# A change to a kernel

A Trainium2 kernel in raw Bass. Each change is traced through the code before it is run; then its result is given, and at the end why.

## The inputs

From the reference program:

~~~python
kernel_name = 'mk_hybrid_d1_jaxref_r8_fc5d6f'
~~~

The reference program's inputs, by name, type and shape:

~~~text
L0_attn_a_x: float32 [1, 2048, 128]
L0_attn_a_adaptive_scale: float32 [16]
L0_attn_a_Wq: float32 [1024, 128]
L0_attn_a_bq: float32 [1024]
L0_attn_a_Wk: float32 [1024, 128]
L0_attn_a_bk: float32 [1024]
L0_attn_a_Wv: float32 [1024, 128]
L0_attn_a_bv: float32 [1024]
L0_attn_a_Wo: float32 [128, 1024]
L0_attn_a_bo: float32 [128]
L0_attn_a_gamma: float32 [128]
L0_attn_a_beta: float32 [128]
L0_attn_b_w_aq: float32 [128, 8, 128]
L0_attn_b_w_ak: float32 [128, 8, 128]
L0_attn_b_w_av: float32 [128, 8, 128]
L0_attn_b_w_ao: float32 [8, 128, 128]
L0_ffn_W1: float32 [128, 512]
L0_ffn_b1: float32 [512]
L0_ffn_W2: float32 [512, 128]
L0_ffn_b2: float32 [128]
~~~

## The kernel

This version passes the check below. Parts that the changes do not touch are left out, as marked.

~~~python
from contextlib import ExitStack
import numpy as np
import concourse.bass as bass
from concourse import mybir
F32 = mybir.dt.float32
F32R = mybir.dt.float32r
F16 = mybir.dt.float16
BF16 = mybir.dt.bfloat16
ALU = mybir.AluOpType
ACT = mybir.ActivationFunctionType
X_AXIS = mybir.AxisListType.X
P = 128
T = 2048
D = 128
TILES = T // P
BLK = 512
BLOCKS = T // BLK
BT = BLK // P
EPS = 1e-5
HA, DA = 16, 64
SCALE_A = DA ** -0.5
ITER_A = HA // 2
UNITS_A = 2 * BLOCKS
STEPS_A = TILES // 2
G_A = UNITS_A * STEPS_A
SLOTS_A = 4
# ... lines 27 to 34 stand in the diff
V2_AT = V1_AT + DA
V3_AT = V2_AT + DA
VCOL = V3_AT + DA
HB, DB = 8, 128
VB = DB + 1
# ... lines 40 to 51 left out
def ring_items_a(ul, step, first, last):
    hs, qb = divmod(ul, BLOCKS)
    items = []
    has_next = not (last and ul == UNITS_A - 1)
    if has_next:
        at = [0, 3, 5, 7, 10, 12, 14, 16, 16]
        items += [("max", i) for i in range(at[step], at[step + 1])]
    if ((ul - 1) % UNITS_A) // BLOCKS == 1 and not (first and ul == 0):
        items += [("turned",)] if step == 3 else [("output",)] if step == 4 else []
    if not (last and hs == 1) and qb < 3 and step in HEAD_STEPS:
        part = HEAD_STEPS.index(step)
        items += [("project", 2 * qb + part)] if qb < 2 else [("values", part)]
    if has_next and step == STEPS_A - 1:
        items += [("rows",)]
    return items
def after_a(ul, step, delay, first, last):
    at = ul * STEPS_A + step - delay
    if at < 0:
        return ()
    before = ring_items_a(at // STEPS_A, at % STEPS_A, first, last)
    return next((item for item in before if item[0] in ("project", "values")), ())
# ... lines 73 to 79 left out
    hs, qb = divmod(ul, BLOCKS)
# ... lines 81 to 100 left out
    hs, qb = divmod(ul, BLOCKS)
    return (hs + (target < qb)) * BLOCKS + target
def count_items(items_of, units, steps_of, last=False):
    return sum(len(items_of(ul, s, False, last)) for ul in range(units) for s in range(steps_of(ul)))
RING_A = count_items(ring_items_a, UNITS_A, lambda ul: STEPS_A)
RING_B = count_items(ring_items_b, UNITS_B, lambda ul: steps_b(ul % BLOCKS))
RING_A_LAST = count_items(ring_items_a, UNITS_A, lambda ul: STEPS_A, last=True)
assert RING_A % 2 == 0 and RING_B % 2 == 0
LEAD_A = BLOCKS + 2 + 16 + 1
LEAD_B = 2 * BLOCKS + BLOCKS + (BT + 1) + (2 * BT + 1) + 1
SKIP = 2
END_A = LEAD_A - SKIP + (ITER_A - 1) * RING_A + RING_A_LAST + 2
def build(nc, x, adaptive_scale, Wq, bq, Wk, bk, Wv, bv, Wo, bo, gamma, beta,
          w_aq, w_ak, w_av, w_ao, W1, b1, W2, b2, rope_cos, rope_sin, out):
    ctx = ExitStack()
    with ctx:
        def sb(name, shape, dt=F32):
            return ctx.enter_context(nc.sbuf_tensor(name, shape, dt))
        def pb(name, shape):
            return ctx.enter_context(nc.psum_tensor(name, shape, F32))
        def sem(name):
            return ctx.enter_context(nc.semaphore(name))
        X = sb("X", [P, TILES, D])
        XN = sb("XN", [P, TILES, D])
        XNT = sb("XNT", [P, T])
        VP = sb("VP", [P, 2, TILES, VCOL], BF16)
        PAB = sb("PAB", [P, 2 * TILES * VB])
        RAW = sb("RAW", [P, 4 * HA * DA])
# ... lines 129 to 135 stand in the diff
        SHARED = sb("SHARED", [P, max(HA * WCOL + 8 * D + T, 2 * T + HB * D)])
        W1s = sb("W1s", [P, INTER])
        W2s = sb("W2s", [P, CH, D])
        ident = sb("ident", [P, P])
        rowmask = sb("rowmask", [AUX, BT, P])
# ... lines 141 to 155 left out
        KH = [sb(f"KH{i}", [P, T], F32R) for i in range(2)]
        KL = [sb(f"KL{i}", [P, T], F32R) for i in range(2)]
        QH = [sb(f"QH{i}", [P, T], F32R) for i in range(2)]
        QL = [sb(f"QL{i}", [P, T], F32R) for i in range(2)]
        ident_r = sb("ident_r", [P, P], F32R)
        later_keys = sb("later_keys", [P, P], F32R)
        later_keys_t = sb("later_keys_t", [P, P], F32R)
        ones_r = sb("ones_r", [AUX, P], F32R)
        MROW = sb("MROW", [AUX, 2, BLK], F32R)
        wqk_raw = RAW[:, 0:HA * P].rearrange("p (h c) -> p h c", c=P)
# ... lines 166 to 172 stand in the diff
        COS = SHARED[:, 0:T]
        SIN = SHARED[:, T:2 * T]
        WAO = SHARED[:, 2 * T:2 * T + HB * D].rearrange("p (h c) -> p h c", c=D)
        WQKB = RAW[:, 0:HB * 2 * DB].rearrange("p (h a c) -> p h a c", a=2, c=DB)
        WVB = RAW[:, HB * 2 * DB:HB * 3 * DB].rearrange("p (h c) -> p h c", c=DB)
        half_ab = SLOTS_A * BLK
        PA = PAB[:, 0:half_ab].bitcast(F16).rearrange("p (s q) -> p s q", s=SLOTS_A)
        PB = PAB[:, half_ab:2 * half_ab].bitcast(F16).rearrange("p (s q) -> p s q", s=SLOTS_A)
# ... lines 181 to 187 left out
        mask_raw = F[:, 0, 0:2 * P].rearrange("p (a c) -> p a c", a=2)
        ST = [pb(f"ST{i}", [P, 2 * BLK]) for i in range(2)]
        RING = [pb(f"RING{i}", [P, BLK]) for i in range(2)]
        OO = pb("OO", [P, 2 * BLK])
        O = [OO[:, 0:BLK], OO[:, BLK:2 * BLK]]
        QUARTER = [ST[i // 2][:, (i % 2) * BLK:(i % 2 + 1) * BLK] for i in range(4)]
        SB = [QUARTER[0], QUARTER[1]]
        OB = [(O[0], QUARTER[2]), (O[1], QUARTER[3])]
        x_in = [sem(f"x_in{b}") for b in range(BLOCKS)]
        w_in = sem("w_in")
# ... lines 198 to 209 left out
        xn_ready = sem("xn_ready")
        xnt_put = sem("xnt_put")
        xnt_ready = sem("xnt_ready")
        wt_put = sem("wt_put")
# ... lines 214 to 220 stand in the diff
        v_rest = sem("v_rest")
        v_ready = sem("v_ready")
        a2_ready = sem("a2_ready")
        xbo = sem("xbo")
# ... lines 225 to 232 left out
        def phase(n):
            s = Phase()
            s.wst_ready = sem(f"wst_ready_{n}")
            s.ring_put = sem(f"ring_put_{n}")
            s.ring_taken = sem(f"ring_taken_{n}")
            s.rope_summed = sem(f"rope_summed_{n}")
            s.high_ready = sem(f"high_ready_{n}")
            s.operands_ready = sem(f"operands_ready_{n}")
            s.max_ready = sem(f"max_ready_{n}")
            s.scores = sem(f"scores_{n}")
# ... lines 243 to 248 left out
        sa, sbb = phase("a"), phase("b")
        def wait(eng, s, value):
            if not isinstance(value, int) or value > 0:
                eng.wait_ge(s, value)
        block = ctx.enter_context(nc.Block())
        @block.sync
        def _(sp):
            xin = x[0].rearrange("(t p) c -> p t c", p=P)
            for b in range(BLOCKS):
                sp.dma_start(X[:, b * BT:(b + 1) * BT, :], xin[:, b * BT:(b + 1) * BT, :]).then_inc(x_in[b], 16)
            sp.dma_start(wqk_raw[0:DA, :, :], Wq.rearrange("(h d) c -> d h c", d=DA)).then_inc(w_in, 16)
# ... lines 260 to 266 stand in the diff
                         ).then_inc(vw_in, 16)
            for dst, src in ((bo_b, bo), (gamma_b, gamma), (beta_b, beta), (b2_b, b2)):
                sp.dma_start(dst[:, :], src.partition_broadcast(P)).then_inc(c_in, 16)
            sp.dma_start(b1c[:, :], b1.rearrange("(j p) -> p j", p=P), allow_slow_non_contiguous=True
                         ).then_inc(fw_in, 16)
            sp.dma_start(W1s[:, :], W1).then_inc(fw_in, 16)
            sp.dma_start(W2s[:, :, :], W2.rearrange("(j p) n -> p j n", p=P)).then_inc(fw_in, 16)
            wait(sp, wt_put, 8)
# ... lines 275 to 280 stand in the diff
            sp.dma_start(WAO, w_ao.rearrange("h d m -> d h m")).then_inc(bweights, 16)
            oout = out[0].rearrange("(t p) c -> p t c", p=P)
            for b in range(BLOCKS):
                wait(sp, x_ready, BLOCKS + b + 1)
                sp.dma_start(oout[:, b * BT:(b + 1) * BT, :], X[:, b * BT:(b + 1) * BT, :]).then_inc(out_done, 16)
            wait(sp, out_done, 16 * BLOCKS)
        @block.gpsimd
        def _(pool):
            tick = [0]
            def link(ins):
                tick[0] += 1
                ins.then_inc(pchain, 1)
                pool.wait_ge(pchain, tick[0])
            link(pool.memset(ident[:, :], 0.0))
            pool.affine_select(out=ident[:, :], in_=ident[:, :], compare_op=ALU.not_equal, fill=1.0, base=0,
                               pattern=[[-1, P]], channel_multiplier=1).then_inc(consts, 1)
            link(pool.memset(mask_raw, 0.0))
# ... lines 298 to 301 left out
            link(pool.memset(rowmask[:, :, :], 0.0))
            for half in range(2):
# ... lines 304 to 306 left out
                if half == 0:
                    link(ins)
            ins.then_inc(consts, 1)
            for i in range(2):
                pool.memset(QH[i][0:DA, :].bitcast(F32), 0.0)
# ... lines 312 to 326 stand in the diff
                pool.wait_ge(v_high, 2 * index + 1)
                pool.tensor_tensor(vf, vf, vp[:, :, V1_AT:V2_AT], ALU.subtract).then_inc(v_rest, 1)
            def values_third(hs, half, index):
                vp = VP[:, hs, half * 8:half * 8 + 8, :]
                vf = VF[:, half, :].rearrange("p (t c) -> p t c", c=DA)
                pool.wait_ge(v_high, 2 * index + 2)
                pool.tensor_tensor(vp[:, :, V3_AT:VCOL], vf, vp[:, :, V2_AT:V3_AT], ALU.subtract
                                   ).then_inc(v_ready, 1)
            def p_low(step, g):
                pool.wait_ge(sa.exps, g + 1)
                wait(pool, sa.pv, g - SLOTS_A + 1)
# ... lines 338 to 345 stand in the diff
            pool.wait_ge(c_in, 64)
            pool.wait_ge(xnt_put, BLOCKS)
            pool.tensor_tensor(XN[:, :, :], XN[:, :, :], bo_b[:, :].unsqueeze(1).broadcast_to((P, TILES, D)),
                               ALU.add).then_inc(xbo, 1)
            pool.tensor_tensor(X[:, :, :], X[:, :, :], beta_b[:, :].unsqueeze(1).broadcast_to((P, TILES, D)),
                               ALU.add).then_inc(xbo, 1)
            def turn_a(it, first=False, last=False):
                for ul in range(UNITS_A):
                    hs, qb = divmod(ul, BLOCKS)
                    head = it * 2 + hs + 1
                    if qb == 0 and not (last and hs == 1):
                        pool.tensor_copy(WST[:, 1 - hs, 0:WCOL], WQK[:, bass.ds(head, 1), :].rearrange(
# ... lines 358 to 366 stand in the diff
                        if step not in LOW_BY_DVE:
                            p_low(step, it * G_A + ul * STEPS_A + step)
            turn_a(0, first=True)
            with pool.Fori(1, ITER_A - 1) as it:
                turn_a(it)
            turn_a(ITER_A - 1, last=True)
            for b in range(BLOCKS):
                pool.wait_ge(y_applied, b + 1)
                y = XN[:, b * BT:(b + 1) * BT, :]
                pool.tensor_tensor(y, y, gamma_b[:, :].unsqueeze(1).broadcast_to((P, BT, D)), ALU.mult
                                   ).then_inc(y_ready, 1)
            pool.wait_ge(bweights, 16 * 6)
            def stage_b(par, head):
                pool.tensor_copy(WST[:, par, 0:2 * DB], WQKB[:, bass.ds(head, 1), :, :].rearrange(
                    "p z a c -> p (z a c)"))
                pool.tensor_copy(WST[:, par, 2 * DB:3 * DB], WVB[:, bass.ds(head, 1), :].rearrange(
                    "p z c -> p (z c)")).then_inc(sbb.wst_ready, 1)
            stage_b(0, 0)
            def rope_sum_b(j, item):
                pool.wait_ge(sbb.ring_taken, item + 1)
                s = j % 2
                pool.tensor_tensor(F[:, s, :], F[:, s, :], SWAP[:, s, :], ALU.add).then_inc(sbb.rope_summed, 1)
            def low_b(hs, j, index):
                q = slice(j // 2 * BLK, (j // 2 + 1) * BLK)
                high, low = ((QH, QL), (KH, KL))[j % 2]
                pool.wait_ge(sbb.high_ready, index + 1)
                pool.tensor_tensor(low[hs][:, q], F[:, j % 2, :], high[hs][:, q].bitcast(F32),
                                   ALU.subtract).then_inc(sbb.operands_ready, 1)
# ... lines 395 to 401 left out
            def heads_b(it, first=False, last=False):
                k = SKIP if first else 0
                for ul in range(UNITS_B):
                    hs, qb = divmod(ul, BLOCKS)
                    head = it * 2 + hs + 1
                    if qb == 0 and not (last and hs == 1):
                        stage_b(1 - hs, head)
                    for step in range(steps_b(qb)):
                        for item in ring_items_b(ul, step, first, last):
                            if item[0] == "project":
                                rope_sum_b(item[1], LEAD_B - SKIP + it * RING_B + k)
                                low_b(1 - hs, item[1], head * 2 * BLOCKS + item[1])
                            k += 1
            heads_b(0, first=True)
            with pool.Fori(1, ITER_B - 1) as it:
                heads_b(it)
            heads_b(ITER_B - 1, last=True)
        @block.scalar
        def _(act):
            def deviations(n):
                act.wait_ge(var_ready, n + 1)
                slot = n % SLOTS_LN
                act.activation(std[:, slot, :], meanvar[:, slot, :, 1], ACT.Sqrt, bias=eps[:, :]
                               ).then_inc(std_ready, 1)
            def transposed_block(n, bank):
                act.wait_ge(xnt_put, n + 1)
                b = n % BLOCKS
                act.activation(XNT[:, b * BLK:(b + 1) * BLK], bank, ACT.Copy).then_inc(xnt_ready, 1)
# ... lines 430 to 459 stand in the diff
                act.wait_ge(sa.ring_taken, item + 1)
                act.activation(vp[:, :, V1_AT:V2_AT], vf, ACT.Copy).then_inc(v_high, 1)
            def values_second(hs, half, index):
                act.wait_ge(v_rest, index + 1)
# ... lines 464 to 470 stand in the diff
            def low_taken(g, ul, step, it):
                before = ul * STEPS_A + step - 2
                if isinstance(it, int) and it * G_A + before < 0:
                    return
                by_dve = before % STEPS_A in LOW_BY_DVE
                s, per_unit = (p_low_dve, len(LOW_BY_DVE)) if by_dve else (p_low_pool, STEPS_A - len(LOW_BY_DVE))
                units, at = divmod(before, STEPS_A)
                count = units * per_unit + sum((i in LOW_BY_DVE) == by_dve for i in range(at + 1))
                act.wait_ge(s, it * (UNITS_A * per_unit) + count)
            def exps_a(it, first=False, last=False):
                k = SKIP if first else 0
                numbers = {}
                for ul in range(UNITS_A):
                    hs, qb = divmod(ul, BLOCKS)
                    for step in range(STEPS_A):
                        g = it * G_A + ul * STEPS_A + step
                        low_taken(g, ul, step, it)
                        act.wait_ge(sa.scores, g + 1)
                        act.activation(PR[:, step % 2, :], ST[step % 2][:, :], ACT.Exp, bias=lift[:, :])
                        wait(act, sa.pv, g - SLOTS_A + 1)
# ... lines 491 to 506 stand in the diff
            with act.Fori(1, ITER_A - 1) as it:
                exps_a(it)
            exps_a(ITER_A - 1, last=True)
            def relus(r, b):
                for j in range(CH):
                    n = (r * BLOCKS + b) * CH + j
                    act.wait_ge(hid_put, n + 1)
                    wait(act, ffn_put, r * BLOCKS + b - 1)
                    act.activation(HID[b % 2][:, j, :], QUARTER[j], ACT.Relu, bias=b1c[:, j:j + 1]
# ... lines 516 to 532 left out
            def high_part_b(hs, j, index, scores_before):
                act.wait_ge(sbb.rope_summed, index + 1)
                wait(act, sbb.scores, scores_before)
                q = slice(j // 2 * BLK, (j // 2 + 1) * BLK)
                high = (QH, KH)[j % 2]
                act.activation(high[hs][:, q], F[:, j % 2, :], ACT.Copy).then_inc(sbb.high_ready, 1)
# ... lines 539 to 544 left out
            def fill(parity, slot, c0):
                act.activation(SB[parity][:, c0:BLK], MB[:, slot, c0:BLK], ACT.Copy).then_inc(sbb.filled, 1)
            act.wait_ge(sbb.primed, 1)
            act.wait_ge(sbb.ring_taken, LEAD_B)
            for step in range(2):
                fill(step, 0, step * P)
            def exps_b(it, first=False, last=False):
# ... lines 552 to 554 left out
                for ul in range(UNITS_B):
# ... lines 556 to 558 left out
                    for step in range(n):
                        c0 = max(0, step - BT * qb) * P
                        act.wait_ge(sbb.scores, g + 1)
                        wait(act, sbb.pv, g - 1)
# ... lines 563 to 573 left out
                        elif spread is not None:
                            if step + 2 == n:
                                act.wait_ge(sbb.ring_taken, spread + 1)
# ... lines 577 to 596 left out
        def _(dve):
            tick = [0]
            loop_base = [None]
            def link(ins):
                ins.then_inc(chain, 1)
                tick[0] += 1
                dve.wait_ge(chain, tick[0] if loop_base[0] is None else loop_base[0] + tick[0])
            def statistics(n, b, src):
                for i in range(BT):
                    ins = dve.bn_stats(stats[:, i, :], src[:, b * BT + i, :])
                link(ins)
# ... lines 608 to 610 left out
            def normalise(n, b, src=X, signal=xn_ready):
# ... lines 612 to 615 left out
                for i in range(BT):
                    ins = dve.tensor_scalar(XN[:, b * BT + i, :], src[:, b * BT + i, :], meanvar[:, slot, i, 0:1],
                                            rstd[:, slot, i:i + 1], ALU.subtract, ALU.mult)
# ... lines 619 to 626 left out
                    dve.wait_ge(x_in[b + 1], 16)
                    dve.wait_ge(var_ready, b + 1)
                    statistics(b + 1, b + 1, X)
                normalise(b, b)
            dve.wait_ge(consts, 3)
# ... lines 632 to 663 stand in the diff
                dve.tensor_tensor(VF[:, half, :].rearrange("p (t c) -> p t c", c=DA),
                                  bank[:, :].rearrange("p (t c) -> p t c", c=DA),
                                  WST[:, hs, BV_AT:WCOL].unsqueeze(1).broadcast_to((P, 8, DA)),
                                  ALU.add).then_inc(sa.ring_taken, 1)
            def take_p_low(step, g):
                dve.wait_ge(sa.exps, g + 1)
                wait(dve, sa.pv, g - SLOTS_A + 1)
                s = step % SLOTS_A
                dve.tensor_tensor(PB[:, s, :], PR[:, step % 2, :], PA[:, s, :], ALU.subtract
                                  ).then_inc(p_low_dve, 1)
            def take_max(s, bank, item, qt, c, width, chunks, last):
                dve.wait_ge(s.ring_put, item + 1)
                dve.reduce_max(maxes[:, qt, c:c + 1], bank[:, 0:width], X_AXIS).then_inc(s.ring_taken, 1)
                if last:
                    dve.wait_ge(s.ring_taken, item + 1)
                    link(dve.tensor_reduce(negmax[:, :], maxes[:, :, 0:chunks], X_AXIS, ALU.max, negate=True))
                    link(dve.tensor_copy(negparts[:, 0:BT].bitcast(F32R), negmax[:, :]))
                    dve.tensor_tensor(negparts[:, BT:AUX], negmax[:, :], negparts[:, 0:BT],
                                      ALU.subtract).then_inc(s.max_ready, 1)
            def take_rows(s, bank, item, dst):
                dve.wait_ge(s.ring_put, item + 1)
                rows = bank[0:AUX, 0:P].unsqueeze(1).broadcast_to((AUX, BT, P))
                dve.tensor_tensor(dst.rearrange("p (a c) -> p a c", c=P), rows, rowmask[:, :, :],
                                  ALU.mult).then_inc(s.ring_taken, 1)
            def take_turned(s, bank, item):
                dve.wait_ge(s.ring_put, item + 1)
                dve.tensor_copy(AT[:, :], bank[:, :]).then_inc(s.ring_taken, 1)
            def take_output(s, bank, item, acc, qb):
                dve.wait_ge(s.ring_put, item + 1)
                a = acc[:, qb * BT:(qb + 1) * BT, :]
                dve.tensor_tensor(a, a, bank[:, :].rearrange("p (a c) -> p a c", c=D),
                                  ALU.add).then_inc(s.ring_taken, 1)
            def normalise_a(ul, units_done):
                hs, qb = divmod(ul, BLOCKS)
                dve.wait_ge(sa.pv, units_done * STEPS_A)
                o = OO[:, :].rearrange("p (b x) -> p b x", b=2)[:, :, 0:2 * VCOL].rearrange(
                    "p b (q c) -> p b q c", c=VCOL)
                for b in range(2):
                    dve.reciprocal(rden[:, 2 * b:2 * b + 2], o[:, b, :, 0])
                    dve.tensor_reduce(OSUM[:, b, :, :], o[:, b, :, V1_AT:VCOL].rearrange(
                        "p q (a c) -> p q c a", a=3), X_AXIS, ALU.add).then_inc(sa.o_taken, 1)
                dve.wait_ge(sa.o_taken, units_done * 2)
                dve.tensor_tensor(A2[:, qb * BT:(qb + 1) * BT, hs * DA:(hs + 1) * DA],
                                  OSUM[:, :, :, :].rearrange("p b q c -> p (b q) c"),
# ... lines 708 to 717 stand in the diff
            for i in range(16):
                n = BLOCKS + 2 + i
                take_max(sa, RING[n % 2], n, i // 4, i % 4, BLK, BLOCKS, i == 15)
            take_rows(sa, RING[(LEAD_A - 1) % 2], LEAD_A - 1, QH[0][0:AUX, 0:BLK])
            dve.wait_ge(xbo, 2)
            def body_a(it, first=False, last=False):
                k = SKIP if first else 0
                for ul in range(UNITS_A):
                    hs, qb = divmod(ul, BLOCKS)
                    nhs, nqb = divmod((ul + 1) % UNITS_A, BLOCKS)
                    u = it * UNITS_A + ul
                    index = (it * 2 + hs + 1) * BLOCKS
# ... lines 730 to 738 stand in the diff
                            bank = RING[(LEAD_A - SKIP + k) % 2]
                            k += 1
                            if item[0] == "max":
                                j = item[1]
                                take_max(sa, bank, n, j // 4, j % 4, BLK, BLOCKS, j == 15)
# ... lines 744 to 750 stand in the diff
                                take_turned(sa, bank, n)
                            else:
                                take_output(sa, bank, n, XN, (qb - 1) % BLOCKS)
                            if i == 0 and late:
                                take_p_low((step - 1) % STEPS_A, it * G_A + ul * STEPS_A + step - 1)
                                late = False
                        if late:
                            take_p_low((step - 1) % STEPS_A, it * G_A + ul * STEPS_A + step - 1)
                return k
            def looped(body, turns):
# ... lines 761 to 764 left out
                with dve.Fori(1, turns - 1) as it:
# ... lines 766 to 771 left out
                return body(turns - 1, last=True)
            links_of = {"body_a": 2 * UNITS_A, "body_b": 3 * UNITS_B}
            looped(body_a, ITER_A)
            def settle(*places):
                for i in places:
# ... lines 777 to 781 left out
                    else:
                        dve.wait_ge(sa.ring_taken, END_A if b == 3 else END_A - 2)
# ... lines 784 to 811 left out
            def take_projected_b(j, bank, item, index):
                dve.wait_ge(sbb.ring_put, item + 1)
                wait(dve, sbb.operands_ready, index - 1)
# ... lines 815 to 819 left out
                dve.tensor_tensor(SWAP[half:P, s, :], r[0:half, :], SIN[half:P, q], ALU.mult
                                  ).then_inc(sbb.ring_taken, 1)
# ... lines 822 to 831 left out
            def take_values_b(hs, part, bank, item):
                dve.wait_ge(sbb.ring_put, item + 1)
                dve.tensor_copy(VBS[:, hs, part * BT:(part + 1) * BT, 0:DB],
                                bank[:, :].rearrange("p (t c) -> p t c", c=DB)).then_inc(sbb.ring_taken, 1)
# ... lines 836 to 861 left out
            def take_spread(slot, bank, item, steps_before):
                dve.wait_ge(sbb.ring_put, item + 1)
                wait(dve, sbb.filled, steps_before)
                dve.tensor_copy(MB[:, slot, :], bank[:, :]).then_inc(sbb.ring_taken, 1)
# ... lines 866 to 900 left out
            n = LEAD_B - SKIP + (ITER_B - 1) * RING_B + k
# ... lines 902 to 904 left out
            dve.wait_ge(sbb.ring_taken, n)
# ... lines 906 to 910 left out
            take_turned(sbb, RING[n % 2], n)
            normalise(4 * BLOCKS + 1, 1)
            take_output(sbb, RING[(n + 1) % 2], n + 1, X, BLOCKS - 1)
            dve.wait_ge(sbb.ring_taken, n + 2)
# ... lines 915 to 920 left out
        def _(pe):
            def turn_block(n, b, bank):
                for i in range(BT):
                    ins = pe.transpose(bank[:, i * P:(i + 1) * P], XN[:, b * BT + i, :], ident[:, :])
                ins.then_inc(xnt_put, 1)
            pe.wait_ge(consts, 1)
            pe.wait_ge(w_in, 80)
# ... lines 928 to 935 stand in the diff
                else:
                    src = (wqk_raw, wqk_raw, wqk_raw, wqk_raw, wv_raw, wv_raw, wo_raw, wo_raw)[i]
                    at = (i if i < 4 else i % 2) * 4
                    for j in range(4):
                        ins = pe.transpose(bank[:, j * P:(j + 1) * P], src[:, at + j, :], ident[:, :])
                ins.then_inc(wt_put, 1)
            for b in range(BLOCKS):
                pe.wait_ge(xn_ready, b + 1)
                wait(pe, xnt_ready, b - 1)
                turn_block(b, b, O[b % 2])
            def claim(s, item):
                wait(pe, s.ring_taken, item - 1)
            def project_a(hs, blk, bank, item, head):
                claim(sa, item)
                pe.wait_ge(sa.wst_ready, head + 1)
                pe.matmul(bank[:, :], WST[:, hs, 0:P], XNT[:, blk * BLK:(blk + 1) * BLK], start=True,
                          stop=True).then_inc(sa.ring_put, 1)
            def values_a(hs, half, bank, item, head):
                claim(sa, item)
                for t in range(8):
                    m = half * 8 + t
                    ins = pe.matmul(bank[:, t * DA:(t + 1) * DA], XNT[:, m * P:(m + 1) * P],
                                    WST[:, hs, WV_AT:BV_AT], start=True, stop=True)
# ... lines 959 to 967 stand in the diff
                pe.matmul(bank[:, :], QL[hs][:, at:at + P], KH[hs][:, c * BLK:(c + 1) * BLK], start=True,
                          stop=True).then_inc(sa.ring_put, 1)
            def rows(s, bank, item, unit):
                claim(s, item)
                pe.wait_ge(s.max_ready, unit + 1)
                pe.transpose(bank[0:AUX, 0:P], negparts[:, :], ident[:, :]).then_inc(s.ring_put, 1)
            def turned(s, bank, item, src, units_done):
                claim(s, item)
                pe.wait_ge(a2_ready if s is sa else s.o_taken, units_done)
                for i in range(BT):
                    ins = pe.transpose(bank[:, i * P:(i + 1) * P], src[:, i, :], ident[:, :])
                ins.then_inc(s.ring_put, 1)
            def output(s, bank, item, w, adjacent=True):
                claim(s, item)
                if adjacent:
                    pe.wait_ge(s.ring_taken, item)
# ... lines 984 to 990 stand in the diff
                project_a(0, blk, RING[blk % 2], blk, 0)
            for half in range(2):
                values_a(0, half, RING[(BLOCKS + half) % 2], BLOCKS + half, 0)
            pe.wait_ge(consts, 4)
            for i in range(16):
                n = BLOCKS + 2 + i
                max_a(0, 0, i, RING[n % 2], n, 0)
            rows(sa, RING[(LEAD_A - 1) % 2], LEAD_A - 1, 0)
            def pv_a(ul, step, unit, j):
                if j == 0:
                    by_dve = step in LOW_BY_DVE
                    s, per_unit = ((p_low_dve, len(LOW_BY_DVE)) if by_dve
                                   else (p_low_pool, STEPS_A - len(LOW_BY_DVE)))
# ... lines 1004 to 1007 left out
                for qt in range(BT):
                    if m == 0 and qt % 2 == 0:
                        wait(pe, sa.o_taken, unit * 2 - 1 + qt // 2)
                    at = j * BLK + qt * P
                    high, low = PA[:, step % SLOTS_A, at:at + P], PB[:, step % SLOTS_A, at:at + P]
                    o = O[qt // 2][:, (qt % 2) * VCOL:(qt % 2 + 1) * VCOL]
                    pe.matmul(o, high, v, start=(m == 0 and qt % 2 == 0), stop=False, skip_group_check=True)
                    ins = pe.matmul(o[:, 0:V3_AT], low, v[:, 0:V3_AT], start=False,
# ... lines 1016 to 1018 left out
            def body_a(it, first=False, last=False):
                k = SKIP if first else 0
                for ul in range(UNITS_A):
# ... lines 1022 to 1024 left out
                    head = it * 2 + hs
                    next_head = it * 2 + (ul + 1) // BLOCKS
                    q = slice(qb * BLK, (qb + 1) * BLK)
                    for step in range(STEPS_A):
                        g = it * G_A + ul * STEPS_A + step
                        if step == 0:
                            pe.wait_ge(sa.ring_taken, LEAD_A - SKIP + it * RING_A + k)
                        wait(pe, sa.exps, g - 1)
# ... lines 1033 to 1063 left out
                        ins.then_inc(sa.scores, 1)
                        ring_items(1)
                        if not (first and ul == 0 and step < LAG_A):
                            same = step >= LAG_A
                            pul, pstep = (ul if same else (ul - 1) % UNITS_A), (step - LAG_A) % STEPS_A
                            if pstep == 0:
                                ring_items(len(items) - place)
                                if qb == 0:
                                    pe.wait_ge(v_ready, head * 2 + 2)
# ... lines 1073 to 1086 left out
            pe.wait_ge(sa.ring_taken, END_A)
            def hidden(r, b):
                pe.wait_ge(xnt_ready, (1 if r == 0 else 3) * BLOCKS + b + 1)
                for j in range(CH):
                    wait(pe, hid_ready, (r * BLOCKS + b - 1) * CH + j + 1)
                    pe.matmul(QUARTER[j], W1s[:, j * P:(j + 1) * P], XNT[:, b * BLK:(b + 1) * BLK], start=True,
                              stop=True).then_inc(hid_put, 1)
            def turn_x(n):
                pe.wait_ge(xn_ready, n + 1)
                wait(pe, xnt_ready, n)
                turn_block(n, n % BLOCKS, O[0])
            def ffn_out(r, b):
                wait(pe, x_ready, r * BLOCKS + b)
# ... lines 1100 to 1116 left out
            def project_b(hs, j, bank, item, head):
                claim(sbb, item)
                pe.wait_ge(sbb.wst_ready, head + 1)
                blk = j // 2
                pe.matmul(bank[:, :], WST[:, hs, (j % 2) * DB:(j % 2 + 1) * DB], XNT[:, blk * BLK:(blk + 1) * BLK],
                          start=True, stop=True).then_inc(sbb.ring_put, 1)
            def values_b(hs, part, bank, item, head):
# ... lines 1124 to 1128 left out
                ins.then_inc(sbb.ring_put, 1)
            def max_b(hs, qb, i, c, bank, item, head):
                if (i, c) == (0, 0):
                    pe.wait_ge(sbb.operands_ready, head * 2 * BLOCKS + 2 * (qb + 1))
                claim(sbb, item)
                width = BLK if c < qb else (i + 1) * P
                at = qb * BLK + i * P
                if c == qb:
                    pe.matmul(bank[:, i * P:(i + 1) * P], ident_r[:, :], later_keys[:, :], start=True, stop=True)
                pe.matmul(bank[:, 0:width], QH[hs][:, at:at + P], KH[hs][:, c * BLK:c * BLK + width],
                          start=(c < qb), stop=True, skip_group_check=True).then_inc(sbb.ring_put, 1)
# ... lines 1140 to 1160 left out
            def spread(slot, bank, item):
                claim(sbb, item)
                pe.wait_ge(sbb.ring_taken, item)
                pe.matmul(bank[:, :], ones_r[:, :], MROW[:, slot, :], start=True, stop=True
                          ).then_inc(sbb.ring_put, 1)
# ... lines 1166 to 1170 left out
            def pv_b(ul, step, g, half):
# ... lines 1172 to 1174 left out
                for qt in range(max(2 * half, step - BT * qb), 2 * half + 2):
                    bank, at = (OB[ul % 2][0], qt * VB) if qt < 3 else (OB[ul % 2][1], 0)
# ... lines 1177 to 1181 left out
            def body_b(it, first=False, last=False):
                k = SKIP if first else 0
                g = it * G_B
                for ul in range(UNITS_B):
                    hs, qb = divmod(ul, BLOCKS)
                    u = it * UNITS_B + ul
                    head = it * 2 + hs
                    for step in range(steps_b(qb)):
# ... lines 1190 to 1202 left out
                        pe.matmul(tile, KH[hs][:, keys], QL[hs][:, q], start=False, stop=True,
                                  skip_group_check=True).then_inc(sbb.scores, 1)
# ... lines 1205 to 1232 left out
                        if not (first and ul == 0 and step == 0):
                            pul = ul if step else (ul - 1) % UNITS_B
                            pstep = step - 1 if step else steps_b(pul % BLOCKS) - 1
                            if step == 1:
                                wait(pe, sbb.o_taken, u - 1)
# ... lines 1238 to 1252 left out
            pe.wait_ge(sbb.ring_taken, n + 2)
# ... lines 1254 to 1289 left out
~~~

## The check

Each version is built for the chip and then run in the instruction-level simulator with its race detector on. The run must end, and the outputs must be finite and agree with the reference within bounds. A version can fail by a data race, a semaphore race, a deadlock, NaN or inf, wrong values, a read of memory that it has not written, or a refusal by the build. The simulator fills memory that was never written with NaN and refuses most reads of bytes that still belong to an earlier tile.

## Change 1, to the kernel above

~~~diff
--- before.py
+++ after.py
@@ -27,8 +27,8 @@
 LAG_A = 2
 LOW_BY_DVE = ()
 HEAD_STEPS = (3, 7)
-PIECES = ((0, 1), (2,), (3,), (4,))
-WV_AT = 2 * DA + 2
+MOVES = 6
+WV_AT = 2 * DA + 1
 BV_AT = WV_AT + DA
 WCOL = BV_AT + DA
 V1_AT = 2
@@ -129,7 +129,9 @@
         PR = sb("PR", [P, 2, 2 * BLK])
         VF = sb("VF", [P, 2, BLK])
         F = sb("F", [P, 2, BLK])
+        HS = sb("HS", [P, 2, BLK])
         WST = sb("WST", [P, 2, 3 * DB])
+        score_scale = sb("score_scale", [P, HA, 2])
         OSUM = sb("OSUM", [P, 2, BT // 2, DA])
         AT = sb("AT", [P, BLK])
         AB = sb("AB", [P, BT, DB])
@@ -166,7 +168,7 @@
         wv_raw = RAW[:, HA * P:HA * P + HA * DA].rearrange("p (j c) -> p j c", c=P)
         wo_raw = RAW[:, HA * P + HA * DA:HA * P + 2 * HA * DA].rearrange("p (j c) -> p j c", c=P)
         braw = F[0:HA, 1, 0:P]
-        sraw = F[0:DA, 1, P:P + HA]
+        sraw = F[:, 1, P:P + HA]
         WQK = SHARED[:, 0:HA * WCOL].rearrange("p (h c) -> p h c", c=WCOL)
         WoT = SHARED[:, HA * WCOL:HA * WCOL + 8 * D].rearrange("p (j c) -> p j c", c=D)
         A2 = SHARED[:, HA * WCOL + 8 * D:HA * WCOL + 8 * D + T].rearrange("p (t c) -> p t c", c=D)
@@ -214,7 +216,7 @@
         wt_act = sem("wt_act")
         wt_dve = sem("wt_dve")
         ones_set = sem("ones_set")
-        k_low = sem("k_low")
+        parts_moved = [sem(f"parts_moved{i}") for i in range(2)]
         p_low_pool = sem("p_low_pool")
         p_low_dve = sem("p_low_dve")
         v_high = sem("v_high")
@@ -260,7 +262,7 @@
             sp.dma_start(wqk_raw[DA:P, :, :], Wk.rearrange("(h d) c -> d h c", d=DA)).then_inc(w_in, 16)
             sp.dma_start(braw[:, 0:DA], bq.rearrange("(h d) -> h d", d=DA)).then_inc(w_in, 16)
             sp.dma_start(braw[:, DA:P], bk.rearrange("(h d) -> h d", d=DA)).then_inc(w_in, 16)
-            sp.dma_start(sraw, adaptive_scale.partition_broadcast(DA)).then_inc(w_in, 16)
+            sp.dma_start(sraw, adaptive_scale.partition_broadcast(P)).then_inc(w_in, 16)
             sp.dma_start(wv_raw, Wv.rearrange("(j p) c -> p j c", p=P)).then_inc(vw_in, 16)
             sp.dma_start(wo_raw, Wo.rearrange("p (j c) -> p j c", c=P)).then_inc(vw_in, 16)
             sp.dma_start(WQK[:, :, BV_AT:WCOL], bv.rearrange("(h d) -> h d", d=DA).partition_broadcast(P)
@@ -275,6 +277,32 @@
             sp.dma_start(WQKB[:, :, 0, :], w_aq).then_inc(bweights, 16)
             sp.dma_start(WQKB[:, :, 1, :], w_ak).then_inc(bweights, 16)
             sp.dma_start(WVB, w_av).then_inc(bweights, 16)
+            def move_parts(hs, blk, item, scores_before):
+                sp.wait_ge(sa.ring_taken, item + 1)
+                wait(sp, sa.scores, scores_before)
+                q = slice(blk * BLK, (blk + 1) * BLK)
+                high, low = HS[:, blk % 2, :], F[:, blk % 2, :]
+                for dst, src in ((KH[hs][0:DA, q], high[DA:P, :]), (KH[hs][DA:P, q], high[DA:P, :]),
+                                 (QL[hs][0:DA, q], high[0:DA, :]), (QL[hs][DA:P, q], low[0:DA, :]),
+                                 (QH[hs][DA:P, q], high[0:DA, :]), (KL[hs][DA:P, q], low[DA:P, :])):
+                    sp.dma_start(dst.bitcast(F32), src).then_inc(parts_moved[blk % 2], 16)
+            def moves_a(it, first=False, last=False):
+                k = SKIP if first else 0
+                for ul in range(UNITS_A):
+                    hs = ul // BLOCKS
+                    head = it * 2 + hs + 1
+                    for step in range(STEPS_A):
+                        for item in ring_items_a(ul, step, first, last):
+                            if item[0] == "project":
+                                move_parts(1 - hs, item[1], LEAD_A - SKIP + it * RING_A + k,
+                                           (head - 1) * BLOCKS * STEPS_A)
+                            k += 1
+            for blk in range(BLOCKS):
+                move_parts(0, blk, blk, 0)
+            moves_a(0, first=True)
+            with sp.Fori(1, ITER_A - 1) as it:
+                moves_a(it)
+            moves_a(ITER_A - 1, last=True)
             wait(sp, sa.ring_taken, END_A)
             sp.dma_start(COS, rope_cos).then_inc(bweights, 16)
             sp.dma_start(SIN, rope_sin).then_inc(bweights, 16)
@@ -312,15 +340,10 @@
                 link(pool.memset(KL[i][0:DA, :].bitcast(F32), 0.0))
                 ins = pool.memset(KL[i][0:AUX, :].bitcast(F32), 1.0)
             ins.then_inc(consts, 1)
-            pool.wait_ge(wt_act, 5)
+            pool.wait_ge(wt_act, 4)
             pool.wait_ge(wt_dve, 5)
             pool.tensor_copy(WST[:, 0, 0:WCOL], WQK[:, 0, :]).then_inc(sa.wst_ready, 1)
             pool.memset(VP[:, :, :, 0:V1_AT], 1.0).then_inc(ones_set, 1)
-            def q_low(hs, blk, index):
-                pool.wait_ge(sa.high_ready, index * 5 + 2)
-                at = QL[hs][0:DA, blk * BLK:(blk + 1) * BLK]
-                pool.tensor_tensor(at, F[0:DA, blk % 2, :], at.bitcast(F32), ALU.subtract
-                                   ).then_inc(sa.operands_ready, 1)
             def values_rest(hs, half, index):
                 vp = VP[:, hs, half * 8:half * 8 + 8, :]
                 vf = VF[:, half, :].rearrange("p (t c) -> p t c", c=DA)
@@ -338,8 +361,6 @@
                 s = step % SLOTS_A
                 pool.tensor_tensor(PB[:, s, :], PR[:, step % 2, :], PA[:, s, :], ALU.subtract
                                    ).then_inc(p_low_pool, 1)
-            for blk in range(BLOCKS):
-                q_low(0, blk, blk)
             for half in range(2):
                 values_rest(0, half, half)
                 values_third(0, half, half)
@@ -358,9 +379,7 @@
                             "p a c -> p (a c)")).then_inc(sa.wst_ready, 1)
                     for step in range(STEPS_A):
                         two, three = (after_a(ul, step, d, first, last) for d in (2, 3))
-                        if two and two[0] == "project":
-                            q_low(1 - hs, two[1], head * BLOCKS + two[1])
-                        elif two:
+                        if two and two[0] == "values":
                             values_rest(1 - hs, two[1], head * 2 + two[1])
                         if three and three[0] == "values":
                             values_third(1 - hs, three[1], head * 2 + three[1])
@@ -430,30 +449,23 @@
             act.wait_ge(const_r, 1)
             for b in range(BLOCKS):
                 deviations(b)
-            for i in range(0, 9, 2):
+            for i in range(4, 8):
                 act.wait_ge(wt_put, i + 1)
                 bank = QUARTER[i % 4]
                 src4 = bank.rearrange("p (a c) -> p a c", c=P)
-                if i < 4:
-                    ins = act.activation(WQK[:, i * 4:i * 4 + 4, 0:P], src4, ACT.Copy)
-                elif i < 6:
-                    ins = act.activation(WQK[:, 0:8, WV_AT:BV_AT], bank.rearrange("p (a c) -> p a c", c=DA), ACT.Copy)
-                elif i < 8:
+                if i < 6:
+                    ins = act.activation(WQK[:, (i - 4) * 8:(i - 3) * 8, WV_AT:BV_AT],
+                                         bank.rearrange("p (a c) -> p a c", c=DA), ACT.Copy)
+                else:
                     ins = act.activation(WoT[:, (i - 6) * 4:(i - 6) * 4 + 4, :], src4, ACT.Copy)
-                else:
-                    ins = act.activation(WQK[:, :, P], bank[:, 0:HA], ACT.Copy)
                 ins.then_inc(wt_act, 1)
             for b in range(BLOCKS):
                 transposed_block(b, O[b % 2][:, :])
-            def high_parts_a(hs, blk, item, scores_before, pieces):
-                act.wait_ge(sa.ring_taken, item + 1)
-                wait(act, sa.scores, scores_before)
-                q = slice(blk * BLK, (blk + 1) * BLK)
-                f = F[:, blk % 2, :]
-                places = ((KH[hs], DA, DA), (QL[hs], 0, 0), (KH[hs], 0, DA), (QL[hs], DA, 0), (QH[hs], DA, 0))
-                for i in pieces:
-                    dst, to, at = places[i]
-                    act.activation(dst[to:to + DA, q], f[at:at + DA, :], ACT.Copy).then_inc(sa.high_ready, 1)
+            def high_parts_a(hs, blk, bank, item, batch):
+                act.wait_ge(sa.ring_put, item + 1)
+                wait(act, parts_moved[blk % 2], batch * MOVES * 16)
+                act.activation(HS[:, blk % 2, :].bitcast(F32R), bank[:, :], ACT.Identity,
+                               bias=WST[:, hs, P:P + 1]).then_inc(sa.high_ready, 1)
             def values_first(hs, half, item):
                 vp = VP[:, hs, half * 8:half * 8 + 8, :]
                 vf = VF[:, half, :].rearrange("p (t c) -> p t c", c=DA)
@@ -464,7 +476,7 @@
                 act.activation(VP[:, hs, half * 8:half * 8 + 8, V2_AT:V3_AT],
                                VF[:, half, :].rearrange("p (t c) -> p t c", c=DA), ACT.Copy).then_inc(v_high, 1)
             for blk in range(BLOCKS):
-                high_parts_a(0, blk, blk, 0, range(5))
+                high_parts_a(0, blk, RING[blk % 2], blk, blk // 2)
             for half in range(2):
                 values_first(0, half, BLOCKS + half)
                 values_second(0, half, half)
@@ -491,16 +503,16 @@
                         act.activation(PA[:, step % SLOTS_A, :], ST[step % 2][:, :], ACT.Exp, bias=lift[:, :]
                                        ).then_inc(sa.exps, 1)
                         head = it * 2 + hs + 1
-                        for delay, pieces in enumerate(PIECES, 1):
+                        for delay in (1, 2):
                             item = after_a(ul, step, delay, first, last)
-                            if item and item[0] == "project":
-                                high_parts_a(1 - hs, item[1], LEAD_A - SKIP + it * RING_A + numbers[item],
-                                             (head - 1) * BLOCKS * STEPS_A, pieces)
-                            elif item and delay == 1:
+                            if item and item[0] == "values" and delay == 1:
                                 values_first(1 - hs, item[1], LEAD_A - SKIP + it * RING_A + numbers[item])
-                            elif item and delay == 2:
+                            elif item and item[0] == "values":
                                 values_second(1 - hs, item[1], head * 2 + item[1])
                         for item in ring_items_a(ul, step, first, last):
+                            if item[0] == "project":
+                                high_parts_a(1 - hs, item[1], RING[(LEAD_A - SKIP + k) % 2],
+                                             LEAD_A - SKIP + it * RING_A + k, head * (BLOCKS // 2) + item[1] // 2)
                             numbers[item] = k
                             k += 1
             exps_a(0, first=True)
@@ -632,32 +644,24 @@
             dve.tensor_copy(ident_r[:, :], ident[:, :])
             dve.tensor_copy(later_keys[:, :], mask_raw[:, 0, :])
             dve.tensor_copy(later_keys_t[:, :], mask_raw[:, 1, :]).then_inc(const_r, 1)
-            for i in range(1, 8, 2):
+            dve.memset(score_scale[:, :, 1], 1.0)
+            dve.wait_ge(w_in, 80)
+            link(dve.tensor_scalar(score_scale[:, :, 0], sraw, SCALE_A, None, ALU.mult))
+            for i in range(4):
                 dve.wait_ge(wt_put, i + 1)
-                bank = QUARTER[i % 4]
-                src4 = bank.rearrange("p (a c) -> p a c", c=P)
-                if i < 4:
-                    ins = dve.tensor_copy(WQK[:, i * 4:i * 4 + 4, 0:P], src4)
-                elif i < 6:
-                    ins = dve.tensor_copy(WQK[:, 8:HA, WV_AT:BV_AT], bank.rearrange("p (a c) -> p a c", c=DA))
-                else:
-                    ins = dve.tensor_copy(WoT[:, (i - 6) * 4:(i - 6) * 4 + 4, :], src4)
-                ins.then_inc(wt_dve, 1)
-            dve.wait_ge(w_in, 80)
-            dve.memset(WQK[DA:P, :, P + 1], 1.0)
-            dve.tensor_scalar(WQK[0:DA, :, P + 1], sraw, SCALE_A, None, ALU.mult).then_inc(wt_dve, 1)
-            def take_projected_a(hs, blk, bank, item, index):
-                dve.wait_ge(sa.ring_put, item + 1)
-                wait(dve, sa.operands_ready, index - 1)
-                wait(dve, sa.high_ready, (index - 1) * 5)
-                wait(dve, k_low, index - 1)
-                dve.tensor_scalar(F[:, blk % 2, :], bank[:, :], WST[:, hs, P:P + 1],
-                                  WST[:, hs, P + 1:P + 2], ALU.add, ALU.mult).then_inc(sa.ring_taken, 1)
-            def take_k_low(hs, blk, index):
-                dve.wait_ge(sa.high_ready, index * 5 + 1)
-                q = slice(blk * BLK, (blk + 1) * BLK)
-                dve.tensor_tensor(KL[hs][DA:P, q], F[DA:P, blk % 2, :], KH[hs][DA:P, q].bitcast(F32),
-                                  ALU.subtract).then_inc(k_low, 1)
+                dve.tensor_tensor(WQK[:, i * 4:i * 4 + 4, 0:P].rearrange("p h (a c) -> p h a c", c=DA),
+                                  QUARTER[i].rearrange("p (h a c) -> p h a c", a=2, c=DA),
+                                  score_scale[:, i * 4:i * 4 + 4, :].unsqueeze(3).broadcast_to((P, 4, 2, DA)),
+                                  ALU.mult).then_inc(wt_dve, 1)
+            dve.wait_ge(wt_put, 9)
+            dve.tensor_copy(WQK[DA:P, :, P], QUARTER[0][DA:P, 0:HA])
+            dve.tensor_tensor(WQK[0:DA, :, P], QUARTER[0][0:DA, 0:HA], score_scale[0:DA, :, 0], ALU.mult
+                              ).then_inc(wt_dve, 1)
+            def take_projected_a(hs, blk, bank, item, index, batch):
+                dve.wait_ge(sa.high_ready, index + 1)
+                wait(dve, parts_moved[blk % 2], batch * MOVES * 16)
+                dve.scalar_tensor_tensor(F[:, blk % 2, :].bitcast(F32R), bank[:, :], WST[:, hs, P:P + 1],
+                                         HS[:, blk % 2, :], ALU.add, ALU.subtract).then_inc(sa.ring_taken, 1)
             def take_values_a(hs, half, bank, item, index):
                 dve.wait_ge(sa.ring_put, item + 1)
                 wait(dve, v_ready, index - 1)
@@ -708,10 +712,7 @@
                                   rden[:, :].unsqueeze(2).broadcast_to((P, BT, DA)), ALU.mult
                                   ).then_inc(a2_ready, 1)
             for blk in range(BLOCKS):
-                take_projected_a(0, blk, RING[blk % 2], blk, blk)
-                if blk:
-                    take_k_low(0, blk - 1, blk - 1)
-            take_k_low(0, BLOCKS - 1, BLOCKS - 1)
+                take_projected_a(0, blk, RING[blk % 2], blk, blk, blk // 2)
             for half in range(2):
                 take_values_a(0, half, RING[(BLOCKS + half) % 2], BLOCKS + half, half)
             dve.wait_ge(consts, 4)
@@ -730,9 +731,6 @@
                     for step in range(STEPS_A):
                         if step == LAG_A and not (first and ul == 0):
                             normalise_a((ul - 1) % UNITS_A, u)
-                        two = after_a(ul, step, 2, first, last)
-                        if two and two[0] == "project":
-                            take_k_low(1 - hs, two[1], index + two[1])
                         late = (step - 1) % STEPS_A in LOW_BY_DVE and not (first and ul == 0 and step == 0)
                         for i, item in enumerate(ring_items_a(ul, step, first, last)):
                             n = LEAD_A - SKIP + it * RING_A + k
@@ -744,7 +742,8 @@
                             elif item[0] == "rows":
                                 take_rows(sa, bank, n, QH[nhs][0:AUX, nqb * BLK:(nqb + 1) * BLK])
                             elif item[0] == "project":
-                                take_projected_a(1 - hs, item[1], bank, n, index + item[1])
+                                take_projected_a(1 - hs, item[1], bank, n, index + item[1],
+                                                 index // 2 + item[1] // 2)
                             elif item[0] == "values":
                                 take_values_a(1 - hs, item[1], bank, n, (it * 2 + hs + 1) * 2 + item[1])
                             elif item[0] == "turned":
@@ -928,8 +927,10 @@
             for i in range(9):
                 if i == 4:
                     pe.wait_ge(vw_in, 48)
-                if i >= 4:
-                    pe.wait_ge(wt_act if i % 2 == 0 else wt_dve, (i - 4) // 2 + 1)
+                if 4 <= i < 8:
+                    pe.wait_ge(wt_dve, i - 3)
+                elif i == 8:
+                    pe.wait_ge(wt_act, 1)
                 bank = QUARTER[i % 4]
                 if i == 8:
                     ins = pe.transpose(bank[:, 0:HA], braw, ident[0:HA, 0:HA])
@@ -959,9 +960,8 @@
                 ins.then_inc(sa.ring_put, 1)
             def max_a(hs, qb, i, bank, item, head):
                 if i == 0 and qb == 0:
-                    pe.wait_ge(sa.operands_ready, (head + 1) * BLOCKS)
-                    pe.wait_ge(k_low, (head + 1) * BLOCKS)
-                    pe.wait_ge(sa.high_ready, (head + 1) * BLOCKS * 5)
+                    for moved in parts_moved:
+                        pe.wait_ge(moved, (head + 1) * (BLOCKS // 2) * MOVES * 16)
                 claim(sa, item)
                 qt, c = divmod(i, BLOCKS)
                 at = qb * BLK + qt * P
@@ -984,7 +984,7 @@
                 for i in range(BT):
                     ins = pe.matmul(bank[:, i * D:(i + 1) * D], AT[:, i * P:(i + 1) * P], w, start=True, stop=True)
                 ins.then_inc(s.ring_put, 1)
-            pe.wait_ge(wt_act, 5)
+            pe.wait_ge(wt_act, 4)
             pe.wait_ge(wt_dve, 5)
             for blk in range(BLOCKS):
                 pe.wait_ge(xnt_ready, blk + 1)
~~~

### Trace

1. Hunks in order.
- Constants: `PIECES` goes, `MOVES = 6`, `WV_AT` 130 to 129, so `WCOL` 258 to 257.
- New SBUF `HS` [P,2,512] and `score_scale` [P,16,2]; `sraw` grows to 128 partitions.
- `k_low` is replaced by two semaphores `parts_moved`.
- sync: `sraw` broadcast to P; new `move_parts`/`moves_a`, six SBUF-to-SBUF DMAs per block.
- gpsimd: `q_low` removed, `wt_act` wait 4.
- scalar: weight evacuation only for i=4..7; `high_parts_a` reads the RING bank into `HS`.
- vector: evacuates i=0..3 and 8 with scaling; `take_projected_a` writes the low part into `F`; `take_k_low` removed.
- tensor: new waits in the weight loop and in `max_a`.

2. Space. `HS` adds 4096 bytes, `score_scale` 128, `SHARED` loses 16 floats (7200 to 7184): net +4160. Printed tensors, with `INTER` 512 implied by the four `QUARTER` banks: X, XN, XNT 24576; VP 12416; PAB 16512; RAW 16384; PR 8192; VF, F, HS 12288; WST 3072; score_scale 128; OSUM 1024; AT, AB 4096; SHARED 28736; W1s, W2s 4096; ident 512; rowmask 2048; the KH/KL/QH/QL eight 65536; ident_r, later_keys pair and ones_r 2048; MROW 4096. That is 205760. The Trainium skill gives about 208 KiB usable per partition, so about 7,000 remain. Lines 141 to 155 are left out; the small names used elsewhere (four [P,128] broadcasts, 2048, plus statistics) fit, but an exact total cannot be formed. No overflow is shown.

3. Weight path. PE i=4 reuses `QUARTER[0]` after `wt_dve` 1 (DVE i=0); i=7 after `wt_dve` 4. i=8 reuses `QUARTER[0]`, last read by ACT at i=4, whose increment is `wt_act` 1. ACT makes 4 increments and DVE 4+1; both final waits match (4 and 5). Can this cycle? DVE waits `wt_put` 9, PE i=8 waits `wt_act` 1, ACT i=4 waits `wt_put` 5, PE i=4 waits `wt_dve` 1: a straight chain.

4. Scaling. Each transposed group is q in 64 columns, then k in 64. `score_scale[...,0]` is scale × SCALE_A and `[...,1]` is 1.0; the bias lands in column P with q (partitions 0:64) scaled and k copied. Formerly the projection did (x+b)·scale, which is algebraically equal. Is `score_scale` complete before its first read? The memset precedes the `tensor_scalar` on the in-order Vector queue, and `link` waits for the latter's completion. `sraw` is on all partitions after `w_in` 80. `F[:,1,128:144]` overlaps neither `braw` (columns 0:128) nor `mask_raw` (slot 0).

5. New operands. `scalar_tensor_tensor` takes one PSUM tensor (`bank`), one SBUF tensor (`HS`) and an SBUF pointer scalar, all starting at partition 0: the one-PSUM-input limit for Vector in the Trainium skill is kept. ACT Identity with a [P,1] bias is legal. The DMAs copy F32 to `dst.bitcast(F32)`, so there is no cast on the sync queue, and the bytes were already written through an F32R view.

6. Operand layout. Before: QL=[low q; high q], KH=[high k; high k]. Now QL=[high q; low q] against the same KH: the same sum. QH[DA:P]=high q and KL[DA:P]=low k as before. QH and KL rows 0:64 stay with the memsets and `take_rows`, untouched by the moves.

7. RING hand-over. Question: can ACT and DVE touch one bank together? ACT waits `ring_put` item+1; DVE waits `high_ready` index+1, one increment per block now, so it reads after ACT. PE's `claim` waits for `ring_taken`, which DVE raises last. ACT's bank `RING[(LEAD_A - SKIP + k) % 2]` equals DVE's, since `RING_A` is asserted even.

8. HS/F slots. For global block 4h+b the earlier blocks of its parity number 2h+b//2, the `batch` passed by both engines. Prologue: blocks 0, 1 use batch 0, blocks 2, 3 wait 96. Head 1 block 0: ACT 1·2+0=2, DVE 4//2+0=2, wait 192. Last head 15 block 3: 31, wait 2976. Six DMAs times 16 is 96, and the waits ask for every increment. Could a later batch fill an earlier count? The next batch of a parity is issued only after `ring_taken` of its item, and DVE first waits the whole previous batch. That closes the partial-count hazard of shared DMA semaphores.

9. DMA sources. `move_parts` waits `ring_taken` item+1, raised by DVE after F is written, and DVE had waited for ACT's HS. `k` starts at `SKIP` and counts every item on sync as on the others.

10. DMA destinations. KH[1-hs] was last read by head c-1, c=head-1; sync waits `scores` ≥ c·32, all of that head's score matmuls and, by PE order, the max matmuls before them. Head 1 (c=0) needs no wait: its buffers are fresh. Readers: `max_a` at i=0, qb=0 waits both semaphores at (head+1)·192; heads 0 and 15 give 192 and 3072, exactly the totals. Score matmuls follow on PE. Phase B's writes to F and KH follow PE work past that wait.

11. Removed waits. `q_low` and `k_low` protected F, QL and KL; `parts_moved` replaces them. Does restaging WST lose protection against ACT's bias read? DVE takes the project only after `high_ready`; values come later on DVE, then `v_high` reaches Pool before the slot's next head two groups on. That order is held.

12. Deadlock. At step 7 of a unit with qb<2, DVE takes project, then rows; project waits ACT after exp 7, which needs scores 7, issued in PE's step 7 after earlier exps. The next unit's step 0 waits for all ring items, none depending on its scores. At step 3 the project is last; `claim` of the item two later needs only exp 3. Sync's `scores` threshold is already met when it is reached. Lines 1033 to 1063 are left out, so exact placement within the step is unseen.

13. `index // 2` with a loop variable is a new division of an expression on DVE; its result, 4(…)/2, is exact. Whether the builder accepts it, the Trainium skill does not say; that is no shown fault.

14. No fault follows from the printed lines. The riskiest new access is the DMA refill of HS/F sharing a semaphore, closed by `wait(dve, parts_moved[blk % 2], batch * MOVES * 16)`. The forecast is a pass; the residual risks are the unseen placement and the builder.

Verdict before the run: it passes the check (chance of passing: 78 in 100).

### Result

The version passed the check.

## Why change 1 passed

A near version read memory that it had not written, or went out of bounds:

~~~text
RuntimeError: Attempt to read data for sbuf tensor SHARED (id: 21) accessed memory that's partially uninitialized
~~~

From that version to this one (the hunks that bear on the fault; 9 others are left out):

~~~diff
--- before.py
+++ after.py
@@ -29,5 +29,5 @@
 HEAD_STEPS = (3, 7)
 MOVES = 6
-WV_AT = 2 * DA + 2
+WV_AT = 2 * DA + 1
 BV_AT = WV_AT + DA
 WCOL = BV_AT + DA
~~~

`WQK` is a view of `SHARED`. Pool copies all columns of a head at once: `pool.tensor_copy(WST[:, 0, 0:WCOL], WQK[:, 0, :])`, and later stagings copy `0:WCOL` too.

The change removes the writers of column 129, `dve.memset(WQK[DA:P, :, P + 1], 1.0)` and the `tensor_scalar` into `WQK[0:DA, :, P + 1]`. In the kernel before the change, those two lines filled that column, so `WV_AT = 2 * DA + 2` left no gap there.

With `WV_AT = 2 * DA + 1` the columns tile: 0 to 127 from the DVE scaling, 128 from the two bias writes, 129 to 192 from ACT, 193 to 256 from the `bv` DMA. `wt_act` 4 and `wt_dve` 5 precede the first copy. The DMA is covered through PE's `vw_in` 48, which comes before the transposes that ACT evacuates.

The near version kept 130, so column 129 had no writer while the copy still spanned 258 columns. The message says a read of `SHARED` was "partially uninitialized"; it names no instruction, so the first Pool copy is the likely reader. The deciding rule is the check's: memory must be written before it is read.

On a chip. No chip run of this version is shown, and a pass in the simulator leaves that open.

The trace in hindsight. The forecast was right, but no step tested the fault the near version shows. Step 1 noted "`WV_AT` 130 to 129" and step 4 placed the bias in column P; neither listed a writer for every column that the Pool copy reads, nor what removing the column P + 1 writes left behind. Steps 3 and 7 to 10 carried the pass on ordering.

Step 9 is false in "`k` starts at `SKIP`": the code has `k = SKIP if first else 0`, so later iterations start at 0. Step 7 gives the wrong reason for the equal banks: ACT and DVE use the same expression, and an even `RING_A` is what keeps it on the parity of the item number. Step 14 is false in "DMA refill of HS/F": the DMAs read both, ACT refills `HS` and DVE refills `F`, and `HS` is guarded by ACT's own `parts_moved` wait, not by the quoted DVE wait.

The result settles the open doubts of step 2 (space), step 12 (placement within the step) and step 13 (`index // 2`), as far as build and simulator go. Steps 2 and 12 rested partly on left-out lines.

To carry over. When a change removes the writes of one column in a packed buffer, list the writers of every column that a remaining whole-row copy still reads, and check that the offsets close the gap.
